# A change to a kernel

A Trainium2 kernel in raw Bass. Each change is traced through the code before it is run; then its result is given, and at the end why.

## The inputs

From the reference program:

~~~python
kernel_name = 'mk_prb_d1_jaxref_r4_21e582'
~~~

The reference program's inputs, by name, type and shape:

~~~text
L0_attn_x: float32 [4, 1024, 256]
L0_attn_Wq: float32 [256, 256]
L0_attn_bq: float32 [256]
L0_attn_Wk: float32 [256, 256]
L0_attn_bk: float32 [256]
L0_attn_Wv: float32 [256, 256]
L0_attn_bv: float32 [256]
L0_attn_Wo: float32 [256, 256]
L0_attn_bo: float32 [256]
L0_ffn_Wr: float32 [256, 8]
L0_ffn_W1: float32 [8, 256, 1024]
L0_ffn_b1: float32 [8, 1024]
L0_ffn_W2: float32 [8, 1024, 256]
L0_ffn_b2: float32 [8, 256]
~~~

## The kernel

This version passes the check below. Parts that the changes do not touch are left out, as marked.

~~~python
from contextlib import ExitStack
import concourse.bass as bass
from concourse import mybir
F32 = mybir.dt.float32
BF16 = mybir.dt.bfloat16
F32R = mybir.dt.float32r
I32 = mybir.dt.int32
U32 = mybir.dt.uint32
ALU = mybir.AluOpType
ACT = mybir.ActivationFunctionType
AX_X = mybir.AxisListType.X
RADD = bass.bass_isa.ReduceOp.add
P = 128
B, S, D = 4, 1024, 256
H, DH = 16, 16
E, DI = 8, 1024
TOK = B * S
TILES = TOK // P
CAP = 2 * TOK // E
KC = D // P
BLK = 512
NBLK = TOK // BLK
BT = BLK // P
HG = 4
GROUPS = B * H // HG
QT = S // P
HALF = S // 2
VW = 32
TERMS = ((0, 0), (0, 1), (1, 0), (0, 2), (2, 0), (1, 1))
SROWS = DH * len(TERMS)
MROWS = 3
ROW = D + E + 1
# ... lines 33 to 37 left out
SCALE = float(D) ** -0.5
NOWHERE = 100000.0
def build(nc, a, out):
    with ExitStack() as top:
        xrow = nc.dram_tensor("xrow", (TOK, ROW), F32, kind="Internal").ap()
        slots_dram = nc.dram_tensor("slot_rows", (E * CAP, ROW), F32, kind="Internal").ap()
        qs_dram = nc.dram_tensor("q_parts", (3, GROUPS, 2 * HG, DH, HALF), BF16, kind="Internal").ap()
        ks_dram = nc.dram_tensor("k_parts", (3, GROUPS, 2 * HG, DH, HALF), BF16, kind="Internal").ap()
        v_dram = nc.dram_tensor("v_groups", (GROUPS, P, QT, HG * VW), F32, kind="Internal").ap()
        keep = Keep(nc, top)
        with ExitStack() as inner:
            stacks = Stacks(nc, inner, qs_dram, ks_dram, v_dram)
            with ExitStack() as ctx:
                norm_stage(nc, ctx, a, keep, stacks, xrow, qs_dram, ks_dram, v_dram)
            with ExitStack() as ctx:
                attention_stage(nc, ctx, keep, stacks, xrow, slots_dram)
        with ExitStack() as inner:
            given = ExpertLoads(nc, inner, a, slots_dram)
            with ExitStack() as ctx:
                project_stage(nc, ctx, a, keep, given, out)
            with ExitStack() as ctx:
                expert_stage(nc, ctx, keep, given, out)
class Keep:
    def __init__(self, nc, ctx):
        def sb(name, shape, dt):
            return ctx.enter_context(nc.sbuf_tensor(name, shape, dt))
        self.ident = sb("ident", [P, P], F32)
        self.identb = sb("identb", [P, P], BF16)
        self.slot = sb("slot", [P, TILES, E], U32)
# ... lines 67 to 73 stand in the diff
        self.tot = sb("tot", [P, E], F32)
        self.wo = sb("wo", [P, KC, D], F32)
        self.bo = sb("bo", [P, D], F32)
        self.psum = ctx.enter_context(nc.psum_tensor("psum", [P, 8, 512], F32))
class Stacks:
    def __init__(self, nc, ctx, qs_dram, ks_dram, v_dram):
        def sb(name, shape, dt=F32):
            return ctx.enter_context(nc.sbuf_tensor(name, shape, dt))
        self.qst = sb("qst", [P, 2, 2, HG, HALF], BF16)
        self.kst = sb("kst", [P, 2, 2, HG, HALF], BF16)
        self.vgr = sb("vgr", [P, 2, QT, HG * VW])
        self.landed = [ctx.enter_context(nc.semaphore("in_stack0")), ctx.enter_context(nc.semaphore("in_stack1"))]
        self.qs_dram, self.ks_dram, self.v_dram = qs_dram, ks_dram, v_dram
    def load(self, sp, g, par):
        for r, (pq, pk) in enumerate(TERMS):
            rows = slice(r * DH, (r + 1) * DH)
            sp.dma_start(self.qst[rows, par, :, :, :].rearrange("r h j s -> r (h j) s"),
                         self.qs_dram[pq, g].rearrange("q r s -> r q s")).then_inc(self.landed[par], 16)
            sp.dma_start(self.kst[rows, par, :, :, :].rearrange("r h j s -> r (h j) s"),
                         self.ks_dram[pk, g].rearrange("q r s -> r q s")).then_inc(self.landed[par], 16)
        sp.dma_start(self.vgr[:, par, :, :], self.v_dram[g]).then_inc(self.landed[par], 16)
class ExpertLoads:
    NL = 3
    def __init__(self, nc, ctx, a, slots_dram):
        def sb(name, shape, dt=F32):
            return ctx.enter_context(nc.sbuf_tensor(name, shape, dt))
        def sem(name):
            return ctx.enter_context(nc.semaphore(name))
        self.w1 = sb("w1", [P, KC, DI])
        self.w2 = sb("w2", [P, FC, D])
        self.b1 = sb("b1", [P, 2, FC])
        self.b2 = sb("b2", [P, 2, D])
        self.rows = sb("rows", [P, 2, ST, ROW])
# ... lines 107 to 121 left out
class Search:
    def __init__(self, ctx, nc, name):
        def sb(what, shape, dt=F32):
            return ctx.enter_context(nc.sbuf_tensor(name + what, shape, dt))
        self.cand = sb("cand", [P, E], I32)
        self.gain = sb("gain", [P, E], I32)
        self.diff = sb("diff", [P, TILES, E])
        self.tree = sb("tree", [P, TILES, E])
        self.took = sb("took", [P, E])
        self.s_step = ctx.enter_context(nc.semaphore(name + "step"))
def find_threshold(pool, keep, search, first_bit, end_bit):
    STEPS = 13
    cand, gain, diff, tree, took, s_step = search.cand, search.gain, search.diff, search.tree, search.took, search.s_step
    thr, tot = keep.thr, keep.tot
    with pool.Fori(first_bit, end_bit) as i:
# ... lines 137 to 139 left out
        bit_i = keep.bits_i[:, bass.ds(i, 1), :].rearrange("p o e -> p (o e)")
        bit_f = keep.bits_f[:, bass.ds(i, 1), :].rearrange("p o e -> p (o e)")
        chained(pool.tensor_tensor(cand[:, :], thr[:, :], bit_i, ALU.add), 1)
        chained(pool.tensor_tensor(diff[:, :, :], keep.prob[:, :, :],
                                   cand[:, :].bitcast(F32).unsqueeze(1).to_broadcast([P, TILES, E]),
                                   ALU.subtract), 2)
        chained(pool.tensor_scalar(tree[:, :, :], diff[:, :, :], 0.0, None, ALU.is_ge), 3)
        chained(pool.tensor_tensor(tree[:, 0:16, :], tree[:, 0:16, :], tree[:, 16:32, :], ALU.add), 4)
        chained(pool.tensor_tensor(tree[:, 0:8, :], tree[:, 0:8, :], tree[:, 8:16, :], ALU.add), 5)
        chained(pool.tensor_tensor(tree[:, 0:4, :], tree[:, 0:4, :], tree[:, 4:8, :], ALU.add), 6)
        chained(pool.tensor_tensor(tree[:, 0:2, :], tree[:, 0:2, :], tree[:, 2:4, :], ALU.add), 7)
        chained(pool.tensor_tensor(tree[:, 0, :], tree[:, 0, :], tree[:, 1, :], ALU.add), 8)
        chained(pool.partition_all_reduce(tot[:, :], tree[:, 0, :], P, RADD), 9)
        chained(pool.tensor_scalar(took[:, :], tot[:, :], float(CAP), None, ALU.is_ge), 10)
        chained(pool.tensor_tensor(took[:, :], took[:, :], bit_f, ALU.mult), 11)
        chained(pool.tensor_copy(gain[:, :], took[:, :]), 12)
        chained(pool.tensor_tensor(thr[:, :], thr[:, :], gain[:, :], ALU.add), 13)
        pool.sem_inc(s_step, -STEPS)
def norm_stage(nc, ctx, a, keep, stacks, xrow, qs_dram, ks_dram, v_dram):
    def sb(name, shape, dt=F32):
        return ctx.enter_context(nc.sbuf_tensor(name, shape, dt))
    def sem(name):
# ... lines 162 to 168 stand in the diff
    std = sb("std", [P, 2, BT])
    rstd = sb("rstd", [P, 2, BT])
    xt = sb("xt", [P, 2, KC, BLK])
    xnt = sb("xnt", [P, KC, TOK])
    wvr = sb("wvr", [P, KC, D + E])
# ... lines 174 to 180 stand in the diff
    lexp = sb("lexp", [P, 2, BT, E])
# ... lines 182 to 188 stand in the diff
    qsw = sb("qsw", [P, 2, BLK])
    qc = sb("qc", [P, 2, BLK])
    qsn = sb("qsn", [P, 2, BLK])
# ... lines 192 to 198 stand in the diff
    s_bits = sem("s_bits")
    s_x = [sem("s_x0"), sem("s_x1")]
    s_stat = sem("s_stat")
    s_soft = sem("s_soft")
    s_var = sem("s_var")
    s_std = sem("s_std")
    s_xn = sem("s_xn")
    s_tr = sem("s_tr")
    s_xt = sem("s_xt")
    s_xnt = sem("s_xnt")
    s_vr = sem("s_vr")
    s_v = sem("s_v")
# ... lines 211 to 218 stand in the diff
    s_pq = sem("s_pq")
    s_qb = sem("s_qb")
    s_rope = sem("s_rope")
    s_q1 = sem("s_q1")
    s_r1 = sem("s_r1")
    s_q2 = sem("s_q2")
# ... lines 225 to 234 stand in the diff
        def _(sp):
            sp.dma_start(keep.ident[:, :], a["c_ident"]).then_inc(s_w, 16)
            for kc in range(KC):
                rows = slice(kc * P, (kc + 1) * P)
                sp.dma_start(wvr[:, kc, 0:D], a["Wv"][rows, :]).then_inc(s_w, 16)
                sp.dma_start(wvr[:, kc, D:D + E], a["Wr"][rows, :]).then_inc(s_w, 16)
            sp.dma_start(bv[:, :], a["bv"].partition_broadcast(P)).then_inc(s_w, 16)
            def load_x(i, k):
                sp.dma_start(xin[:, k, :, :], x_blocks[i * 2 + k]).then_inc(s_x[k], 16)
# ... lines 244 to 272 stand in the diff
                        for m in range(KC):
                            r = (n * 2 + q) * KC + m
                            k = r % 2
                            sp.wait_ge(s_q3, b * 8 + (r + 1))
                            for g in range(2):
                                sp.dma_start(q_blocks[q][b, m, n, g],
                                             parts[g * HG * DH:(g + 1) * HG * DH, k, :, :]).then_inc(s_qst[k], 16)
# ... lines 280 to 291 stand in the diff
            pool.dma_start(bits_i[:, :, :], a["c_bits"].partition_broadcast(P)).then_inc(s_bits, 16)
            pool.memset(ones[:, :], 1.0).then_inc(s_pool, 1)
            pool.iota(tid_i[:, :], [[P, TILES]], 0, channel_multiplier=1).then_inc(s_pool, 1)
# ... lines 295 to 315 stand in the diff
                for t in range(BT):
                    dve.bn_stats(stats[:, k, t, :], xin[:, k, t, :]).then_inc(s_stat, 1)
                dve.wait_ge(s_stat, BT)
                for t in range(BT):
                    dve.bn_aggr(mean_var[:, k, t, :], stats[:, k, t, :]).then_inc(s_stat, 1)
                dve.wait_ge(s_stat, 2 * BT)
                dve.tensor_scalar(var_eps[:, k, :], mean_var[:, k, :, 1], EPS, None, ALU.add).then_inc(s_var, 1)
            def normalise(i, k, n):
                dve.wait_ge(s_std, n + 1)
# ... lines 325 to 339 stand in the diff
                dve.wait_ge(s_soft, 1)
                dve.tensor_tensor(lsh[:, k, :, :], lg[:, k, :, :],
                                  lmax[:, k, :].unsqueeze(2).to_broadcast([P, BT, E]), ALU.subtract).then_inc(s_sh, 1)
            def probabilities(n, k):
                dve.wait_ge(s_ex, n + 1)
                dve.tensor_reduce(lsum[:, k, :], lexp[:, k, :, :], AX_X, ALU.add).then_inc(s_soft, 1)
                dve.wait_ge(s_soft, 2)
# ... lines 347 to 363 stand in the diff
            statistics(0, 0)
            normalise(0, 0, 0)
            statistics(0, 1)
            with dve.Fori(0, NBLK // 2 - 1) as i:
                blocks(i, False)
            blocks(NBLK // 2 - 1, True)
            swap = [j ^ 1 for j in range(32)]
            for k in range(2):
                dve.wait_ge(s_store[k], 16)
            def turn(n, r):
                k = r % 2
                pos = slice(BLK * (r // 4), BLK * (r // 4) + BLK)
                dve.wait_ge(s_qb, n + 3)
                dve.tensor_tensor(qc[:, k, :], qb[:, k, :], cos[:, pos], ALU.mult).then_inc(s_dve, 1)
                dve.stream_shuffle(qsw[:, k, :], qb[:, k, :], swap).then_inc(s_dve, 1)
            def rotate(n, r):
                k = r % 2
                pos = slice(BLK * (r // 4), BLK * (r // 4) + BLK)
                dve.wait_ge(s_dve, n * 3 + 2)
                dve.tensor_tensor(qsn[:, k, :], qsw[:, k, :], sin[:, pos], ALU.mult).then_inc(s_dve, 1)
                dve.wait_ge(s_dve, n * 3 + 3)
                dve.tensor_tensor(qr[:, k, :], qc[:, k, :], qsn[:, k, :], ALU.add).then_inc(s_rope, 1)
# ... lines 386 to 404 left out
        def _(act):
            act.sem_inc(s_xnt, 1)
            act.sem_inc(s_qb, 2)
            def turned(n, k):
                act.wait_ge(s_tr, n * 2 + 1)
                act.copy(xt[:, k, 0, :], ps[:, k * 2, :]).then_inc(s_xt, 1)
                act.wait_ge(s_tr, n * 2 + 2)
                act.copy(xt[:, k, 1, :], ps[:, k * 2 + 1, :]).then_inc(s_xt, 1)
            def kept(n, k):
                for kc in range(KC):
                    act.copy(xnt[:, kc, bass.ds(n * BLK, BLK)], ps[:, k * 2 + kc, :]).then_inc(s_xnt, 1)
            def blocks(i, last):
                for k in range(2):
# ... lines 418 to 421 left out
                    act.activation(lexp[:, k, :, :], lsh[:, k, :, :], ACT.Exp).then_inc(s_ex, 1)
# ... lines 423 to 431 left out
            act.copy(xt[:, 0, 0, :], ps[:, 0, :]).then_inc(s_xt, 1)
            act.wait_ge(s_tr, 2)
            act.copy(xt[:, 0, 1, :], ps[:, 1, :]).then_inc(s_xt, 1)
            for kc in range(KC):
                act.copy(xnt[:, kc, 0:BLK], ps[:, kc, :]).then_inc(s_xnt, 1)
            with act.Fori(0, NBLK // 2 - 1) as i:
                blocks(i, False)
            blocks(NBLK // 2 - 1, True)
            for q in range(2):
                act.wait_ge(s_qst[q], 16)
            def biased(n, r):
                k, q, m = r % 2, r // 2 % 2, r % 2
                act.wait_ge(s_pq, n + 1)
                act.activation(qb[:, k, :], ps[:, k, :], ACT.Identity, bias=bqk[:, q, m:m + 1]).then_inc(s_qb, 1)
# ... lines 446 to 448 left out
                    n = b * 8 + r
                    act.wait_ge(s_rope, n + 1)
                    act.wait_ge(s_qst[k], b * 128 + (32 * (r // 2) + 16))
                    act.copy(parts[:, k, 0, :], qr[:, k, :]).then_inc(s_q1, 1)
                    if not (last and r >= 6):
                        biased(n + 2, (r + 2) % 8)
                    act.wait_ge(s_r1, n + 1)
                    act.copy(parts[:, k, 1, :], rest[:, k, :]).then_inc(s_q2, 1)
            for r in range(2):
                biased(r, r)
            with act.Fori(0, B - 1) as b:
                products(b, False)
            products(B - 1, True)
        @block.tensor
        def _(pe):
            pe.wait_ge(s_w, 16 * NW)
            def turn(n, k):
# ... lines 466 to 472 stand in the diff
                    n = i * 2 + k
                    pe.wait_ge(s_xt, n * 2 + 2)
                    pe.wait_ge(s_v, n + 1)
                    for t in range(BT):
# ... lines 477 to 483 stand in the diff
                        turn(n + 1, 1 - k)
            pe.wait_ge(s_xn, 1)
            turn(0, 0)
            with pe.Fori(0, NBLK // 2 - 1) as i:
                blocks(i, False)
# ... lines 489 to 494 stand in the diff
                    for kc in range(KC):
                        last = pe.matmul(ps[:, k, :], wqk[:, q, kc, m * P:(m + 1) * P],
                                         xnt[:, kc, bass.ds(b * S + blk * BLK, BLK)],
                                         start=(kc == 0), stop=(kc == KC - 1))
                    last.then_inc(s_pq, 1)
def attention_stage(nc, ctx, keep, stacks, xrow, slots_dram):
    def sb(name, shape, dt=F32):
        return ctx.enter_context(nc.sbuf_tensor(name, shape, dt))
    def sem(name):
        return ctx.enter_context(nc.semaphore(name))
    ps = keep.psum
    SB, TB, OB = 0, 4, 6
    qst, kst, vgr, in_stack = stacks.qst, stacks.kst, stacks.vgr, stacks.landed
    pt = sb("pt", [P, 2, HG, HALF])
    mx = sb("mx", [P, 2, HG, QT // 2])
    negm = sb("negm", [P, 2, 2 * MROWS, HG, QT // 2], BF16)
    mrest = sb("mrest", [P, 2, HG, QT // 2])
    mrow = sb("mrow", [MROWS * HG * QT // 2, 2, P], BF16)
    osb = sb("osb", [P, 2, HALF])
    den = sb("den", [P, 2, QT // 2, HG])
    stage = sb("stage", [P, 2, ROW])
    where = sb("where", [P, 2, E], U32)
    prob, thr, tot = keep.prob, keep.thr, keep.tot
    diff = sb("a_diff", [P, TILES, E])
    mask = sb("mask", [P, 2, TILES, E], BF16)
    inside = sb("inside", [P, 2, TILES, E])
    off0 = sb("off0", [P, 2, TILES, E])
    off1 = sb("off1", [P, 2, TILES, E])
    rank = sb("rank", [P, 2, TILES, E])
    fits = sb("fits", [P, TILES, E])
    slot_f = sb("slot_f", [P, TILES, E])
    slot_t = sb("slot_t", [P, TILES, E])
# ... lines 527 to 531 left out
    s_const = sem("a_const")
# ... lines 533 to 554 left out
    with nc.Block() as block:
        @block.sync
        def _(sp):
            def put_max(g, par, half):
                sp.wait_ge(mrow_ready, g * 2 + (half + 1))
                n = HG * QT // 2
                for part in range(MROWS):
                    sp.dma_start(qst[SROWS + part:SROWS + part + 1, par, half, :, :].rearrange("o j (q t) -> o (j q) t", t=P),
                                 mrow[part * n:(part + 1) * n, half, :]).then_inc(mrow_in[half], 16)
            stacks.load(sp, 1, 1)
            put_max(0, 0, 0)
            put_max(0, 0, 1)
            def group(g, par):
                put_max(g + 1, 1 - par, 0)
                sp.wait_ge(pv_done, g * UNITS + UNITS)
                stacks.load(sp, g + 2, par)
# ... lines 571 to 577 left out
        def _(pool):
            rows = xrow.rearrange("(t p) c -> t p c", p=P)
# ... lines 580 to 583 left out
            done = [0]
            def chain(instruction):
                done[0] += 1
                instruction.then_inc(s_slot, 1)
                pool.wait_ge(s_slot, done[0])
            find_threshold(pool, keep, search, FIRST_BITS, BITS)
            chain(pool.tensor_tensor(diff[:, :, :], prob[:, :, :],
                                     thr[:, :].bitcast(F32).unsqueeze(1).to_broadcast([P, TILES, E]), ALU.subtract))
# ... lines 592 to 595 left out
            for shift in (1, 2, 4, 8, 16):
                chain(pool.tensor_copy(dst[:, :, 0:shift, :], src[:, :, 0:shift, :]))
                chain(pool.tensor_tensor(dst[:, :, shift:TILES, :], src[:, :, shift:TILES, :],
                                         src[:, :, 0:TILES - shift, :], ALU.add))
                src, dst = dst, src
            chain(pool.tensor_tensor(rank[:, :, :, :], src[:, :, :, :], inside[:, :, :, :], ALU.add))
            above = dst
            chain(pool.tensor_tensor(above[:, 0, 0, :], rank[:, 0, TILES - 1, :], mask[:, 0, TILES - 1, :], ALU.add))
            chain(pool.affine_select(out=above[:, 0, 1, :], in_=above[:, 0, 0, :], compare_op=ALU.is_ge, fill=0.0,
                                     base=-(P - 1), pattern=[[0, E]], channel_multiplier=1))
            chain(pool.partition_all_reduce(tot[:, :], above[:, 0, 1, :], P, RADD))
            chain(pool.tensor_tensor(rank[:, 1, :, :], rank[:, 1, :, :],
                                     tot[:, :].unsqueeze(1).to_broadcast([P, TILES, E]), ALU.add))
            chain(pool.tensor_scalar(fits[:, :, :], rank[:, 1, :, :], float(CAP), None, ALU.is_lt))
            chain(pool.tensor_tensor(fits[:, :, :], fits[:, :, :], mask[:, 1, :, :], ALU.mult))
            for e in range(E):
                chain(pool.tensor_scalar(rank[:, :, :, e], rank[:, :, :, e], float(CAP * e) - NOWHERE, None, ALU.add))
            chain(pool.tensor_tensor(slot_f[:, :, :], rank[:, 0, :, :], mask[:, 0, :, :], ALU.mult))
            chain(pool.tensor_tensor(slot_t[:, :, :], rank[:, 1, :, :], fits[:, :, :], ALU.mult))
            chain(pool.tensor_tensor(slot_f[:, :, :], slot_f[:, :, :], slot_t[:, :, :], ALU.add))
            chain(pool.tensor_scalar(keep.slot[:, :, :], slot_f[:, :, :], NOWHERE, None, ALU.add))
            def scatter(i, par):
                pool.tensor_copy(where[:, par, :], keep.slot[:, bass.ds(i * 2 + par, 1), :].rearrange("p o e -> p (o e)"))\
# ... lines 619 to 621 left out
                pool.sem_inc(s_where, -1)
                for e in range(E):
                    pool.indirect_dma_start(
                        out=slots_dram[:, :], out_offset=bass.IndirectOffsetOnAxis(ap=where[:, par, e:e + 1], axis=0),
                        in_=stage[:, par, :], in_offset=None, bounds_check=E * CAP - 1, oob_is_err=False,
                    ).then_inc(sent[par], 16)
            with pool.Fori(0, TILES // 2 - 1) as i:
                for par in range(2):
                    scatter(i, par)
                for par in range(2):
                    pool.wait_ge(sent[par], i * (16 * E) + 16 * E)
                    pool.sem_inc(s_freed, 1)
                    load(i * 2 + (par + 2), par)
            for par in range(2):
                scatter(TILES // 2 - 1, par)
            for par in range(2):
                pool.wait_ge(sent[par], TILES // 2 * E * 16)
        @block.tensor
        def _(pe):
            def scores_t(g, par, u, half_turn):
                half, kt = u // QT, u % QT
                for j in range(HG):
                    n = g * (UNITS * HG) + (u * HG + j)
# ... lines 645 to 648 left out
                    pe.matmul(ps[:, TB + j % 2, :], kst[0:SROWS + MROWS, par, kt // 4, j, kt % 4 * P:(kt % 4 + 1) * P],
                              qst[0:SROWS + MROWS, par, half, j, :],
                              start=True, stop=True).then_inc(st_ready, 1)
                    yield
            def scores(g, par, s):
                qt, j = s // HG, s % HG
                n = g * (QT * HG) + s
                if not (isinstance(g, int) and n < 2):
                    pe.wait_ge(max_done, n - 1)
                for half in range(2):
                    last = pe.matmul(ps[:, SB + 2 * (s % 2) + half, :], qst[0:SROWS, par, qt // 4, j, qt % 4 * P:(qt % 4 + 1) * P],
                                     kst[0:SROWS, par, half, j, :], start=True, stop=True)
                last.then_inc(s_ready, 1)
            def outputs(g, par, u):
                half, kt = u // QT, u % QT
                if kt == 0:
                    pe.wait_ge(mrow_ready, g * 2 + (half + 1))
                pe.wait_ge(exp_done, g * (UNITS * HG) + (u + 1) * HG)
                for j in range(HG):
                    last = pe.matmul(ps[VW * j:VW * (j + 1), OB + half, :], vgr[:, par, kt, VW * j:VW * (j + 1)],
                                     pt[:, u % 2, j, :], start=(kt == 0), stop=(kt == QT - 1))
                last.then_inc(pv_done, 1)
            def turn_max(g, half):
                n = MROWS * HG * QT // 2
                pe.wait_ge(neg_ready, g * 2 + (half + 1))
                pe.transpose(ps[0:2 * n, OB + half, 0:P // 2].bitcast(BF16),
                             negm[:, half, :, :, :].rearrange("p a j q -> p (a j q)"), keep.identb[:, :]).then_inc(neg_t, 1)
            def turn_outputs(g, half):
                pe.wait_ge(o_copied, g * 2 + (half + 1))
                for t in range(QT // 2):
                    last = pe.transpose(ps[:, OB + half, t * P:(t + 1) * P], osb[:, half, t * P:(t + 1) * P],
                                        keep.ident[:, :])
                last.then_inc(o_t, 1)
# ... lines 682 to 688 stand in the diff
            turn_max(0, 0)
            for _ in scores_t(0, 0, 0, 0):
                pass
            def tiles_of_scores(g, par, u, first, last):
                if u >= LAG and not last:
                    return [(g + 1, 1 - par, 2 * (u - LAG) + n) for n in range(2)]
                if u < LAG and not first:
                    return [(g, par, 2 * (u + UNITS - LAG) + n) for n in range(2)]
                return []
            def group(g, par, turns, first, last):
                for u in range(UNITS):
                    tiles = tiles_of_scores(g, par, u, first, last)
                    if u == LAG and not last:
                        pe.wait_ge(in_stack[1 - par], turns * (16 * NLOAD) + 16 * NLOAD)
                    if u + 1 < UNITS:
                        ahead = scores_t(g, par, u + 1, 0)
                    else:
# ... lines 706 to 725 left out
                    if first and u == UNITS - 2:
                        pe.wait_ge(mrow_ready, 3)
                        pe.wait_ge(s_mask, 2)
                        count(keep.upper)
                    if first and u == UNITS - 1:
                        pe.wait_ge(s_ins, 2)
                        count(keep.ones)
# ... lines 733 to 740 left out
        def _(act):
            def rows_of_max(g, half):
                n = MROWS * HG * QT // 2
# ... lines 744 to 746 left out
                act.copy(mrow[:, half, :], ps[0:n, OB + half, 0:P // 2].bitcast(BF16)).then_inc(mrow_ready, 1)
            def copy_outputs(g, half):
# ... lines 749 to 751 left out
                act.copy(osb[:, half, :], ps[:, OB + half, :]).then_inc(o_copied, 1)
            def group(g, first, last):
                for u in range(UNITS):
                    if not (first and u < 2):
                        act.wait_ge(pv_done, g * UNITS + (u - 1))
                    for j in range(HG):
                        act.wait_ge(st_ready, g * (UNITS * HG) + (u * HG + j + 1))
                        act.activation(pt[:, u % 2, j, :], ps[:, TB + j % 2, :], ACT.Exp, scale=SCALE).then_inc(exp_done, 1)
                    if u == 1 and not first:
                        copy_outputs(g - 1, 1)
                    if u == TURN_B + 1:
                        rows_of_max(g, 1)
                    if u == QT + 1:
                        copy_outputs(g, 0)
                    if u == TURN_A + 1 and not last:
                        rows_of_max(g + 1, 0)
            rows_of_max(0, 0)
            group(0, True, False)
            with act.Fori(0, GROUPS - 2) as i:
                group(i + 1, False, False)
            group(GROUPS - 1, False, True)
# ... lines 773 to 782 stand in the diff
                dve.tensor_reduce(mx[:, qt // 4, j, qt % 4:qt % 4 + 1], ps[:, SB + 2 * (s % 2):SB + 2 * (s % 2) + 2, :]
                                  .rearrange("p b n -> p (b n)"), AX_X, ALU.max).then_inc(max_done, 1)
            def split_max(g, half):
                m = mx[:, half, :, :]
                dve.wait_ge(max_done, g * (QT * HG) + (half + 1) * (QT * HG // 2))
                if not (isinstance(g, int) and g == 0):
                    dve.wait_ge(neg_t, g * 2 + (half - 1))
                at = g * 6 + 3 * half
                dve.tensor_scalar(negm[:, half, 0, :, :], m, -1.0, None, ALU.mult).then_inc(split, 1)
                dve.wait_ge(split, at + 1)
                dve.scalar_tensor_tensor(out=mrest[:, half, :, :], in0=m, scalar=-1.0, in1=negm[:, half, 0, :, :],
                                         op0=ALU.mult, op1=ALU.subtract).then_inc(split, 1)
                dve.wait_ge(split, at + 2)
                dve.tensor_copy(negm[:, half, 1, :, :], mrest[:, half, :, :]).then_inc(split, 1)
                dve.wait_ge(split, at + 3)
                dve.tensor_tensor(negm[:, half, 2, :, :], mrest[:, half, :, :], negm[:, half, 1, :, :],
                                  ALU.subtract).then_inc(neg_ready, 1)
            def normalise(pair, par, half):
                g = pair * 2 + par
                o = ps[:, OB + half, :].rearrange("p (t j w) -> p t j w", t=QT // 2, j=HG)
                dve.wait_ge(o_t, g * 2 + (half + 1))
                dve.reciprocal(den[:, half, :, :], o[:, :, :, DH]).then_inc(o_rec, 1)
                dve.wait_ge(o_rec, g * 2 + (half + 1))
                where_to = keep.heads[:, bass.ds(pair, 1), half * (QT // 2):(half + 1) * (QT // 2),
                                      par * HG * DH:(par + 1) * HG * DH]
                dve.tensor_tensor(where_to.rearrange("p o t (j d) -> p (o t) j d", j=HG), o[:, :, :, 0:DH],
                                  den[:, half, :, :].unsqueeze(3).to_broadcast([P, QT // 2, HG, DH]),
                                  ALU.mult).then_inc(o_norm, 1)
            for s in range(QT * HG):
# ... lines 812 to 814 left out
            def group(pair, par, first, last):
                g = pair * 2 + par
                for u in range(UNITS):
# ... lines 818 to 830 left out
                    if first and u == UNITS - 1:
                        counts = ps[:, OB, :].rearrange("p (m t e) -> p m t e", m=2, t=TILES)
# ... lines 833 to 835 left out
                        for m in range(2):
                            dve.tensor_copy(off0[:, m, 1:TILES, :], counts[:, m, 0:TILES - 1, :]).then_inc(s_ins, 1)
# ... lines 838 to 843 left out
def project_stage(nc, ctx, a, keep, given, out):
    def sb(name, shape, dt=F32):
        return ctx.enter_context(nc.sbuf_tensor(name, shape, dt))
    def sem(name):
        return ctx.enter_context(nc.semaphore(name))
    ps = keep.psum
    PB = 4
    xres = sb("xres", [P, 2, PB, D])
    base = sb("base", [P, 2, PB, D])
    fin = sb("fin", [P, 2, PB, D])
# ... lines 854 to 866 left out
    with nc.Block() as block:
        @block.sync
        def _(sp):
            sp.dma_start(keep.wo[:, :, :], a["Wo"].rearrange("(c p) n -> p c n", p=P)).then_inc(stored[0], 16)
            sp.dma_start(keep.bo[:, :], a["bo"].partition_broadcast(P)).then_inc(stored[1], 16)
# ... lines 872 to 889 left out
        def _(pool):
            with pool.Fori(0, B) as b:
                for q in range(QT):
                    pool.wait_ge(s_ht, b * QT + (q + 1))
                    pool.sem_inc(s_seen, 1)
                    pool.tensor_copy(turn[:, q % 2, :, :],
                                     keep.heads[:, bass.ds(b * KC, KC), q, :]).then_inc(s_turn, 1)
        @block.tensor
        def _(pe):
            def turn_tile(b, q):
                pe.wait_ge(s_turn, b * QT + (q + 1))
                pe.wait_ge(s_hc, b * QT + (q + 1))
                for kc in range(KC):
                    last = pe.transpose(ps[:, q % 2, kc * P:(kc + 1) * P], turn[:, q % 2, kc, :], keep.ident[:, :])
                last.then_inc(s_ht, 1)
            def product(b, q):
# ... lines 906 to 908 left out
                for kc in range(KC):
                    last = pe.matmul(ps[:, 2 + k, 0:D], ht[:, k, kc, :], keep.wo[:, kc, :],
                                     start=(kc == 0), stop=(kc == KC - 1))
                last.then_inc(s_y, 1)
            pe.sem_inc(s_ht, 2)
            pe.sem_inc(s_y, 2)
# ... lines 915 to 925 left out
        def _(act):
            act.sem_inc(s_hc, 2)
            with act.Fori(0, B) as b:
                for q in range(QT):
# ... lines 930 to 932 left out
                    act.copy(ht[:, k, :, :].rearrange("p c n -> p (c n)"), ps[:, k, 0:KC * P]).then_inc(s_hc, 1)
        @block.vector
        def _(dve):
            dve.sem_inc(s_fin, 2)
            dve.wait_ge(stored[1], 16)
            with dve.Fori(0, B) as b:
                for h in range(2):
                    dve.wait_ge(in_x[h], b * 16 + 16)
                    dve.tensor_tensor(base[:, h, :, :], xres[:, h, :, :],
                                      keep.bo[:, :].unsqueeze(1).to_broadcast([P, PB, D]), ALU.add).then_inc(s_base, 1)
                    dve.wait_ge(s_base, b * 2 + (h + 1))
                    dve.wait_ge(stored[h], b * 16 + 16)
                    for t in range(PB):
                        q = h * PB + t
                        dve.wait_ge(s_y, b * QT + (q + 3))
                        dve.tensor_tensor(fin[:, h, t, :], ps[:, 2 + q % 2, 0:D], base[:, h, t, :], ALU.add).then_inc(s_fin, 1)
def expert_stage(nc, ctx, keep, given, out):
    def sb(name, shape, dt=F32):
        return ctx.enter_context(nc.sbuf_tensor(name, shape, dt))
    def sem(name):
        return ctx.enter_context(nc.semaphore(name))
    ps = keep.psum
# ... lines 955 to 958 left out
    w2h = sb("w2_high", [P, FC, D], F32R)
    w2l = sb("w2_low", [P, FC, D], F32R)
# ... lines 961 to 967 left out
    ysum = sb("ysum", [P, 2, D])
    yout = sb("yout", [P, ST, D])
# ... lines 970 to 988 left out
    OUT = (4, 5, 2, 3)
    out_rows = out.rearrange("b s d -> (b s) d")
    with nc.Block() as block:
# ... lines 992 to 1011 left out
        def _(pool):
            def low(part, whole, high, ready):
                pool.tensor_tensor(part, whole, high.bitcast(F32), ALU.subtract).then_inc(ready, 1)
            pool.sem_inc(adds_done, 1)
            pool.wait_ge(w1h_ready, 1)
            low(w1l[:, :, :], w1[:, :, :], w1h[:, :, :], w1l_ready)
            def expert(e, k, last):
# ... lines 1019 to 1024 left out
                pool.sem_inc(s_seen, 1)
                for t in range(ST):
                    pool.wait_ge(y_out, e * ST + (t + 1))
                    pool.sem_inc(s_seen, 1)
                    pool.indirect_dma_start(
                        out=out_rows, out_offset=bass.IndirectOffsetOnAxis(ap=ids[:, k, t:t + 1], axis=0),
                        in_=yout[:, t, :], in_offset=None, bounds_check=TOK - 1, compute_op=ALU.add,
                    ).then_inc(added, 16)
                pool.wait_ge(added, e * (16 * ST) + 16 * ST)
                pool.sem_inc(adds_done, 1)
            experts(pool, expert)
        @block.tensor
        def _(pe):
            def turn_rows(e, k, first):
                pe.wait_ge(in_rows[k], 16 * NL if first else (e - k) * (8 * NL) + 16 * NL)
                for b in range(4):
                    kc, half = b // 2, b % 2
# ... lines 1042 to 1045 left out
                    for t in range(4):
                        last = pe.transpose(ps[:, TURN[b], t * P:(t + 1) * P],
                                            rows[:, k, half * 4 + t, kc * P:(kc + 1) * P], keep.ident[:, :])
                    last.then_inc(turned, 1)
            pe.sem_inc(y_ready, 1)
            turn_rows(0, 0, True)
            def expert(e, k, last):
                pe.wait_ge(w1l_ready, e + 1)
                pe.wait_ge(x_in, e * 4 + 4)
                for f in range(FC):
# ... lines 1056 to 1059 left out
                    parts = [(w, x, kc) for w, x in ((w1h, xh), (w1h, xl), (w1l, xh)) for kc in range(KC)]
                    for n, (w, x, kc) in enumerate(parts):
                        for half in range(2):
                            done = pe.matmul(ps[:, 2 * (f % 2) + half, :], w[:, kc, chunk],
                                             x[:, kc, half * 512:(half + 1) * 512],
                                             start=(n == 0), stop=(n == len(parts) - 1))
                    done.then_inc(h_ready, 1)
# ... lines 1067 to 1069 left out
                def outputs(t, chunks):
                    slots = slice(t * P, (t + 1) * P)
                    for f in chunks:
                        if t == 0:
                            pe.wait_ge(h_parts, e * FC + (f + 3))
                        for n, (h, w) in enumerate(((hh, w2h), (hh, w2l), (hl, w2h))):
                            done = pe.matmul(ps[:, OUT[t % 4], 0:D], h[:, f, slots], w[:, f, :],
                                             start=(f == 0 and n == 0), stop=(f == FC - 1 and n == 2))
                    if FC - 1 in chunks:
                        done.then_inc(y_ready, 1)
# ... lines 1080 to 1089 left out
        def _(act):
            act.sem_inc(h_in, 2)
            act.wait_ge(in_w1, 16)
            act.copy(w1h[:, :, :], w1[:, :, :]).then_inc(w1h_ready, 1)
            def expert(e, k, last):
# ... lines 1095 to 1097 left out
                for f in range(FC):
                    act.wait_ge(h_ready, e * FC + (f + 1))
                    act.wait_ge(h_parts, e * FC + (f + 1))
                    act.activation(hidden[:, f % 2, :].rearrange("p (b n) -> p b n", b=2),
                                   ps[:, 2 * (f % 2):2 * (f % 2) + 2, :],
# ... lines 1103 to 1108 left out
        def _(dve):
            def split_rows(e, first):
                for b in range(4):
                    kc, half = b // 2, b % 2
                    at = slice(half * 512, (half + 1) * 512)
                    dve.wait_ge(turned, b + 1 if first else e * 4 + (b + 1))
                    dve.tensor_copy(xh[:, kc, at], ps[:, TURN[b], :]).then_inc(x_high, 1)
                    dve.wait_ge(x_high, b + 1 if first else e * 4 + (b + 1))
                    dve.tensor_tensor(xl[:, kc, at], ps[:, TURN[b], :], xh[:, kc, at].bitcast(F32),
                                      ALU.subtract).then_inc(x_in, 1)
            dve.sem_inc(y_sum, 4)
            dve.sem_inc(h_parts, 2)
            split_rows(0, True)
            def expert(e, k, last):
                dve.wait_ge(in_rows[k], (e - k) * (8 * NL) + 16 * NL)
                dve.tensor_copy(gain[:, k, :], rows[:, k, :, bass.ds(e + D, 1)].rearrange("p t o -> p (t o)"))
                dve.tensor_copy(ids[:, k, :], rows[:, k, :, ROW - 1]).then_inc(s_ids, 1)
# ... lines 1126 to 1134 left out
                for t in range(ST):
                    dve.wait_ge(y_ready, e * ST + (t + 2))
                    dve.tensor_tensor(ysum[:, t % 2, :], ps[:, OUT[t % 4], 0:D], b2[:, k, :], ALU.add).then_inc(y_sum, 1)
# ... lines 1138 to 1140 left out
                    dve.tensor_scalar(yout[:, t, :], ysum[:, t % 2, :], gain[:, k, t:t + 1], None,
                                      ALU.mult).then_inc(y_out, 1)
            experts(dve, expert)
_NAMES = {"x": "L0_attn_x", "Wq": "L0_attn_Wq", "bq": "L0_attn_bq", "Wk": "L0_attn_Wk", "bk": "L0_attn_bk",
          "Wv": "L0_attn_Wv", "bv": "L0_attn_bv", "Wo": "L0_attn_Wo", "bo": "L0_attn_bo", "Wr": "L0_ffn_Wr",
          "W1": "L0_ffn_W1", "b1": "L0_ffn_b1", "W2": "L0_ffn_W2", "b2": "L0_ffn_b2"}
def constants(np):
    freq = (np.float32(1.0) / np.float32(10000.0) ** (np.arange(0, DH, 2, dtype=np.float32) / np.float32(DH))).astype(np.float32)
    angle = (np.arange(S, dtype=np.float32)[None, :] * freq[:, None]).astype(np.float32)
    angle = np.tile(np.repeat(angle, 2, axis=0), (P // DH, 1))
# ... lines 1151 to 1154 left out
def kernel(**inputs):
# ... lines 1156 to 1168 left out
    out = nc.dram_tensor("out_0", (B, S, D), _mybir.dt.float32, kind="ExternalOutput").ap()
# ... lines 1170 to 1172 left out
~~~

## The check

Each version is built for the chip and then run in the instruction-level simulator with its race detector on. The run must end, and the outputs must be finite and agree with the reference within bounds. A version can fail by a data race, a semaphore race, a deadlock, NaN or inf, wrong values, a read of memory that it has not written, or a refusal by the build. The simulator fills memory that was never written with NaN and refuses most reads of bytes that still belong to an earlier tile.

## Change 1, to the kernel above

~~~diff
--- before.py
+++ after.py
@@ -67,7 +67,8 @@
         self.heads = sb("heads", [P, GROUPS // 2, QT, 2 * HG * DH], F32)
         self.upper = sb("upper", [P, P], BF16)
         self.ones = sb("ones", [P, P], BF16)
-        self.prob = sb("prob", [P, TILES, E], F32)
+        self.tail = sb("tail", [P, TILES, E + 1], F32)
+        self.prob = self.tail[:, :, 0:E]
         self.thr = sb("thr", [P, E], I32)
         self.bits_i = sb("bits_i", [P, BITS, E], I32)
         self.bits_f = sb("bits_f", [P, BITS, E], F32)
@@ -162,7 +163,7 @@
         return ctx.enter_context(nc.semaphore(name))
     ps = keep.psum
     xin = sb("xin", [P, 2, BT, D])
-    row = sb("row", [P, 2, BT, ROW])
+    xn = sb("xn", [P, 2, BT, D])
     stats = sb("stats", [P, 2, BT, 6])
     mean_var = sb("mean_var", [P, 2, BT, 2])
     var_eps = sb("var_eps", [P, 2, BT])
@@ -174,7 +175,7 @@
     wqk = sb("wqk", [P, 2, KC, D])
     bqk = sb("bqk", [P, 2, KC])
     bv = sb("bv", [P, D])
-    vst = sb("vst", [P, 2, BT, H, VW])
+    vst = sb("vst", [P, 2, H // HG, BT, HG, VW])
     lg = sb("lg", [P, 2, BT, E])
     lmax = sb("lmax", [P, 2, BT])
     lsh = sb("lsh", [P, 2, BT, E])
@@ -182,7 +183,6 @@
     lsum = sb("lsum", [P, 2, BT])
     lrec = sb("lrec", [P, 2, BT])
     tid_i = sb("tid_i", [P, TILES], I32)
-    tid = sb("tid", [P, TILES])
     cos = sb("cos", [P, S])
     sin = sb("sin", [P, S])
     qb = sb("qb", [P, 2, BLK])
@@ -192,7 +192,7 @@
     qr = sb("qr", [P, 2, BLK])
     rest = sb("rest", [P, 2, BLK])
     parts = sb("parts", [P, 2, 3, BLK], BF16)
-    upper, ones, thr, tot, prob = keep.upper, keep.ones, keep.thr, keep.tot, keep.prob
+    upper, ones, thr = keep.upper, keep.ones, keep.thr
     bits_i, bits_f = keep.bits_i, keep.bits_f
     search = Search(ctx, nc, "early_")
     s_w = sem("s_w")
@@ -211,8 +211,9 @@
     s_sh = sem("s_sh")
     s_ex = sem("s_ex")
     s_prob = sem("s_prob")
-    s_row = sem("s_row")
     s_store = [sem("s_store0"), sem("s_store1")]
+    s_vst = [sem("s_vst0"), sem("s_vst1")]
+    s_tail = sem("s_tail")
     s_pool = sem("s_pool")
     s_const = sem("s_const")
     s_one = sem("s_one")
@@ -225,10 +226,10 @@
     s_q3 = sem("s_q3")
     s_dve = sem("s_dve")
     s_qst = [sem("s_qst0"), sem("s_qst1")]
-    NW = 8
+    NW = 6
     x_blocks = a["x"].rearrange("b (n t p) d -> (b n) p t d", p=P, t=BT)
-    row_blocks = xrow.rearrange("(n t p) c -> n p t c", p=P, t=BT)
-    v_blocks = v_dram.rearrange("(b g) p (n t) c -> b n p t g c", g=H // HG, t=BT)
+    row_blocks = xrow[:, 0:D].rearrange("(n t p) c -> n p t c", p=P, t=BT)
+    v_blocks = v_dram.rearrange("(b g) p (n t) c -> b n p g (t c)", g=H // HG, t=BT)
     q_blocks = [t.rearrange("a (b m g) (n j) r s -> b m n g (j r) a s", b=B, m=KC, n=S // BLK) for t in (qs_dram, ks_dram)]
     with nc.Block() as block:
         @block.sync
@@ -244,29 +245,34 @@
             for k in range(2):
                 load_x(0, k)
             for q, (w, b) in enumerate((("Wq", "bq"), ("Wk", "bk"))):
-                sp.dma_start(wqk[:, q, :, :], a[w].rearrange("(c p) n -> p c n", p=P)).then_inc(s_w, 16)
+                sp.dma_start(wqk[:, q, :, :], a[w].rearrange("(c p) n -> p c n", p=P)).then_inc(s_vst[q], 16)
                 sp.dma_start(bqk[:, q, :], a[b]).then_inc(s_qst[q], 16)
             sp.dma_start(cos[:, :], a["c_cos"]).then_inc(s_store[0], 16)
             sp.dma_start(sin[:, :], a["c_sin"]).then_inc(s_store[1], 16)
-            def store_block(b, k):
-                sp.wait_ge(s_row, 1)
-                sp.sem_inc(s_row, -1)
-                sp.dma_start(row_blocks[b * 2 + k], row[:, k, :, :]).then_inc(s_store[k], 16)
-                for g in range(H // HG):
-                    sp.dma_start(v_blocks[b, k, :, :, g, :],
-                                 vst[:, k, :, g * HG:(g + 1) * HG, :].rearrange("p t h w -> p t (h w)")).then_inc(s_store[k], 16)
+            def store_xn(i, k):
+                sp.dma_start(row_blocks[i * 2 + k], xn[:, k, :, :]).then_inc(s_store[k], 16)
+            def store_v(b, k):
+                sp.wait_ge(s_v, b * 2 + (k + 2))
+                sp.dma_start(v_blocks[b, k], vst[:, k, :, :, :, :].rearrange("p g t h w -> p g (t h w)")).then_inc(s_vst[k], 16)
             sp.wait_ge(s_xn, 1)
+            store_xn(0, 0)
             load_x(1, 0)
             with sp.Fori(0, NBLK // 2 - 2) as i:
                 for k in range(2):
                     sp.wait_ge(s_xn, i * 2 + (k + 2))
+                    store_xn(i + k, 1 - k)
                     load_x(i + (1 + k), 1 - k)
-                    store_block(i, k)
-            sp.wait_ge(s_xn, NBLK - 2)
-            load_x(NBLK // 2 - 1, 1)
-            for i in range(NBLK // 2 - 2, NBLK // 2):
-                for k in range(2):
-                    store_block(i, k)
+                    store_v(i, k)
+            for n in range(NBLK - 4, NBLK):
+                if n + 1 < NBLK:
+                    sp.wait_ge(s_xn, n + 2)
+                    store_xn((n + 1) // 2, (n + 1) % 2)
+                if n + 3 < NBLK:
+                    load_x((n + 3) // 2, (n + 3) % 2)
+                store_v(n // 2, n % 2)
+            sp.wait_ge(s_const, 2)
+            sp.wait_ge(s_prob, NBLK)
+            sp.dma_start(xrow[:, D:ROW].rearrange("(t p) c -> p t c", p=P), keep.tail[:, :, :]).then_inc(s_tail, 16)
             def store_parts(b):
                 for n in range(S // BLK):
                     for q in range(2):
@@ -280,12 +286,13 @@
             with sp.Fori(0, B - 1) as b:
                 store_parts(b)
             for k in range(2):
-                sp.wait_ge(s_store[k], NBLK // 2 * 5 * 16 + 16)
+                sp.wait_ge(s_vst[k], NBLK // 2 * 16 + 16)
                 sp.wait_ge(s_qst[k], 4 * 2 * 16 + 16)
             stacks.load(sp, 0, 0)
             store_parts(B - 1)
+            sp.wait_ge(s_tail, 16)
             for k in range(2):
-                sp.wait_ge(s_store[k], NBLK // 2 * 5 * 16 + 16)
+                sp.wait_ge(s_store[k], NBLK // 2 * 16 + 16)
                 sp.wait_ge(s_qst[k], B * 4 * 2 * 16 + 16)
         @block.gpsimd
         def _(pool):
@@ -295,21 +302,23 @@
             pool.wait_ge(s_pool, 2)
             pool.affine_select(out=upper[:, :], in_=ones[:, :], compare_op=ALU.is_gt, fill=0.0, base=0,
                                pattern=[[1, P]], channel_multiplier=-1).then_inc(s_const, 1)
-            pool.tensor_copy(tid[:, :], tid_i[:, :]).then_inc(s_const, 1)
+            pool.tensor_copy(keep.tail[:, :, E], tid_i[:, :]).then_inc(s_const, 1)
             pool.wait_ge(s_w, 16 * NW)
             pool.wait_ge(s_bits, 16)
             pool.tensor_copy(keep.identb[:, :], keep.ident[:, :]).then_inc(s_const, 1)
             pool.tensor_copy(bits_f[:, :, :], bits_i[:, :, :]).then_inc(s_const, 1)
             pool.memset(thr[:, :], 0).then_inc(s_const, 1)
             pool.wait_ge(s_const, 5)
-            pool.wait_ge(s_prob, 2 * NBLK)
+            pool.memset(stacks.kst[SROWS:P, :, :, :, :], 1.0).then_inc(s_const, 1)
+            pool.wait_ge(s_const, 6)
+            pool.wait_ge(s_prob, NBLK)
             find_threshold(pool, keep, search, 0, FIRST_BITS)
         @block.vector
         def _(dve):
-            dve.memset(vst[:, :, :, :, :], 1.0).then_inc(s_one, 1)
+            dve.memset(vst[:, :, :, :, :, :], 1.0).then_inc(s_one, 1)
             dve.sem_inc(s_v, 1)
             dve.wait_ge(s_one, 1)
-            dve.wait_ge(s_const, 5)
+            dve.wait_ge(s_const, 2)
             dve.wait_ge(s_w, 16 * NW)
             def statistics(i, k):
                 dve.wait_ge(s_x[k], i * 16 + 16)
@@ -325,15 +334,17 @@
                 dve.reciprocal(rstd[:, k, :], std[:, k, :]).then_inc(s_stat, 1)
                 dve.wait_ge(s_stat, 2 * BT + 1)
                 dve.sem_inc(s_stat, -(2 * BT + 1))
-                dve.wait_ge(s_store[k], i * 80 + 16)
+                dve.wait_ge(s_store[k], i * 16 + 16)
                 for t in range(BT):
-                    last = dve.tensor_scalar(row[:, k, t, 0:D], xin[:, k, t, :], mean_var[:, k, t, 0:1],
+                    last = dve.tensor_scalar(xn[:, k, t, :], xin[:, k, t, :], mean_var[:, k, t, 0:1],
                                              rstd[:, k, t:t + 1], ALU.subtract, ALU.mult)
                 last.then_inc(s_xn, 1)
-            def values(n, k):
-                dve.wait_ge(s_vr, n + 1)
-                dve.tensor_tensor(vst[:, k, :, :, 0:DH], ps[:, 4:4 + BT, 0:D].rearrange("p t (h d) -> p t h d", h=H),
-                                  bv[:, :].rearrange("p (h d) -> p h d", h=H).unsqueeze(1).to_broadcast([P, BT, H, DH]), ALU.add)
+            def values(n, i, k):
+                dve.wait_ge(s_vst[k], i * 16 + 16)
+                for t in range(BT):
+                    dve.wait_ge(s_vr, n * BT + (t + 1))
+                    dve.tensor_tensor(vst[:, k, :, t, :, 0:DH], ps[:, 4 + t, 0:D].rearrange("p (g h d) -> p g h d", g=H // HG, d=DH),
+                                      bv[:, :].rearrange("p (g h d) -> p g h d", g=H // HG, d=DH), ALU.add)
                 dve.tensor_copy(lg[:, k, :, :], ps[:, 4:4 + BT, D:D + E]).then_inc(s_v, 1)
                 dve.wait_ge(s_v, n + 2)
                 dve.tensor_reduce(lmax[:, k, :], lg[:, k, :, :], AX_X, ALU.max).then_inc(s_soft, 1)
@@ -347,17 +358,14 @@
                 dve.reciprocal(lrec[:, k, :], lsum[:, k, :]).then_inc(s_soft, 1)
                 dve.wait_ge(s_soft, 3)
                 dve.sem_inc(s_soft, -3)
-                dve.tensor_tensor(row[:, k, :, D:D + E], lexp[:, k, :, :],
+                dve.tensor_tensor(keep.tail[:, bass.ds(n * BT, BT), 0:E], lexp[:, k, :, :],
                                   lrec[:, k, :].unsqueeze(2).to_broadcast([P, BT, E]), ALU.mult).then_inc(s_prob, 1)
-                dve.tensor_tensor(prob[:, bass.ds(n * BT, BT), :], lexp[:, k, :, :],
-                                  lrec[:, k, :].unsqueeze(2).to_broadcast([P, BT, E]), ALU.mult).then_inc(s_prob, 1)
-                dve.tensor_copy(row[:, k, :, ROW - 1], tid[:, bass.ds(n * BT, BT)]).then_inc(s_row, 1)
             def blocks(i, last):
                 for k in range(2):
                     n = i * 2 + k
                     if not (last and k == 1):
                         normalise(i + k, 1 - k, n + 1)
-                    values(n, k)
+                    values(n, i, k)
                     if not last:
                         statistics(i + 1, k)
                     probabilities(n, k)
@@ -466,7 +474,7 @@
                 for kc in range(KC):
                     for t in range(BT):
                         last = pe.transpose(ps[:, k * 2 + kc, t * P:(t + 1) * P],
-                                            row[:, k, t, kc * P:(kc + 1) * P], keep.ident[:, :])
+                                            xn[:, k, t, kc * P:(kc + 1) * P], keep.ident[:, :])
                     last.then_inc(s_tr, 1)
             def blocks(i, last):
                 for k in range(2):
@@ -477,7 +485,7 @@
                         for kc in range(KC):
                             done = pe.matmul(ps[:, 4 + t, 0:D + E], xt[:, k, kc, t * P:(t + 1) * P],
                                              wvr[:, kc, :], start=(kc == 0), stop=(kc == KC - 1))
-                    done.then_inc(s_vr, 1)
+                        done.then_inc(s_vr, 1)
                     if not (last and k == 1):
                         pe.wait_ge(s_xn, n + 2)
                         pe.wait_ge(s_xnt, n * KC + 1)
@@ -489,6 +497,8 @@
             blocks(NBLK // 2 - 1, True)
             with pe.Fori(0, B) as b:
                 pe.wait_ge(s_xnt, KC * NBLK + 1)
+                for q in range(2):
+                    pe.wait_ge(s_vst[q], 16)
                 for r in range(8):
                     k, blk, q, m = r % 2, r // 4, r // 2 % 2, r % 2
                     pe.wait_ge(s_qb, b * 8 + (r + 1))
@@ -682,7 +692,6 @@
             def count(weights):
                 flat_mask = mask[:, :, :, :].rearrange("p m t e -> p (m t e)")
                 pe.matmul(ps[:, OB, :], weights[:, :], flat_mask, start=True, stop=True).then_inc(s_pre, 1)
-            pe.wait_ge(s_const, 2)
             pe.wait_ge(in_stack[0], 16 * NLOAD)
             for s in range(QT * HG):
                 scores(0, 0, s)
@@ -773,10 +782,9 @@
             copy_outputs(GROUPS - 1, 1)
         @block.vector
         def _(dve):
-            dve.memset(kst[SROWS:P, :, :, :, :], 1.0).then_inc(s_const, 1)
             dve.memset(negm[:, :, :, :, :], 0.0).then_inc(s_const, 1)
             dve.memset(off0[:, :, 0, :], 0.0).then_inc(s_ins, 1)
-            dve.wait_ge(s_const, 2)
+            dve.wait_ge(s_const, 1)
             def take_max(g, s):
                 qt, j = s // HG, s % HG
                 dve.wait_ge(s_ready, g * (QT * HG) + (s + 1))
~~~

### Trace

1. Hunks in order.
   - Keep: `prob` becomes the view `self.tail[:, :, 0:E]` of a new [P, 32, 9] tile.
   - norm_stage tiles: `row` becomes `xn` [P,2,BT,D]; `vst` is laid out [P,2,4,BT,4,32]; `tid` goes; `s_row` goes; `s_vst[2]` and `s_tail` arrive; `NW` 8 to 6.
   - Views: `row_blocks` covers `xrow[:, 0:D]`; `v_blocks` becomes "b n p g (t c)".
   - SP: Wq/Wk loads count on `s_vst[q]`; `store_xn` and `store_v` replace `store_block`; one tail DMA; new final waits.
   - Pool: token index goes into `keep.tail[:, :, E]`; `kst` memset moves here from attention; `s_prob` target NBLK.
   - DVE: waits on `s_const` 2, `s_store`, `s_vst`; per-tile `s_vr`; one probability write.
   - PE: reads `xn`; `s_vr` per tile; waits on `s_vst` before wqk.
   - Attention: PE wait on `s_const` 2 removed; DVE memset removed; DVE wait 1.

2. Weights count. `s_w` now gets ident 1, wvr 2 per kc times 2 = 4, bv 1: total 6, so 96 = 16 * NW. The two weight loads went to `s_vst`. This agrees.

3. `s_vst[k]` sequence. The weight load gives 16. `values(n, i, k)` waits for `i*16+16`: i=0 needs 16 (weights), i=1 needs 32, the store of block i-1 of that parity. `store_v(b, k)` is issued after `s_v >= b*2+k+2`. Could a store's partial increments mix with the weight load? The first `store_v(0,k)` is issued after `lg` of block n=k, which follows the DVE wait for 16 on `s_vst[k]`. So only one DMA is in flight per semaphore. Total 1+4 DMAs: 80 = `NBLK // 2 * 16 + 16` with NBLK = 8. It closes.

4. Does `s_v >= n+2` mean the `vst` writes landed? `sem_inc(s_v,1)`, then `tensor_copy(lg...)` increments on block n to n+2. The four adds into `vst` precede it on DVE without increments. DVE is strict FIFO and the removed code also let one add precede the same copy with that increment. An engine's in-order completion makes the later increment cover the adds; the same reliance is in `normalise`, where `last.then_inc(s_xn, 1)` covers four ops. The store in the old code waited on `s_row`, given by a still later copy, but the PE reading all four `row` tiles off `s_xn` shows the pattern.

5. `s_v` reaching PE: PE waits `s_v >= n+1` before overwriting banks 4..7 for block n; `lg` reading banks 4-7 gives n+1 after block n-1. Within block n, DVE now reads bank 4+t after `s_vr >= n*BT + t + 1` while PE writes bank 4+t+1: different banks, so no collision. `lg` reads all four after t=3's wait. PE increment now sits inside the t loop, 4 per block: 32 in total, matching `n * BT + (t + 1)`.

6. Stores of `xn`. `normalise(i,k,n)` waits `s_store[k] >= i*16+16`: i=0 needs cos/sin (16), i=1 needs `store_xn(0,k)`. The SP order: `s_xn>=1`, `store_xn(0,0)`, `load_x(1,0)`. Loop i=0..1: k=0 waits `s_xn >= 2`, `store_xn(0,1)`, `load_x(1,1)`, `store_v(0,0)`; k=1 waits 3, `store_xn(1,0)`, `load_x(2,0)`, `store_v(0,1)`. i=1: `s_xn>=4`, `store_xn(1,1)`, `load_x(2,1)`, `store_v(1,0)`; then 5, `store_xn(2,0)`, `load_x(3,0)`, `store_v(1,1)`. Tail n=4: waits 6, `store_xn(2,1)`, `load_x(3,1)`, `store_v(2,0)`; n=5: waits 7, `store_xn(3,0)`, `store_v(2,1)`; n=6: waits 8, `store_xn(3,1)`, `store_v(3,0)`; n=7: `store_v(3,1)`. Each block is stored once, and four loads per parity occur. `i + k` with 1-k gives (0,1) at i=0,k=0 and (1,0) at i=0,k=1, as needed.

7. Could SP order deadlock? DVE in blocks(0), k=0: `normalise(0,1,1)`, `values(0)`, `statistics(1,0)` needing `load_x(1,0)`, already issued; then `probabilities(0)`. k=1: `normalise(1,0,2)` needs `store_xn(0,0)`, issued; `values(1)`; `statistics(1,1)` needs `load_x(1,1)`, issued after `s_xn>=2`. SP then blocks at `store_v(0,0)` on `s_v>=2`, given in `values(0)`. Next `s_xn>=3` from normalise n=2. Then `store_v(0,1)` needs `values(1)`. DVE i=1,k=0: `normalise(1,1,3)` needs `store_xn(0,1)`; `values(2)` needs `s_vst[0]>=32` from `store_v(0,0)`; `statistics(2,0)` needs `load_x(2,0)`, issued before `store_v(0,1)`. No ring.

8. When is `xn` rewritten against PE's transposes? `normalise(1,0,2)` writes `xn[:,0]`, read by `turn(0,0)`. PE's ordering for that: DVE's new wait covers only the store DMA. In the old code, `s_store[k] >= i*80+16` required store_block(0,k), hence `s_row` of block 0, hence `s_vr` of block 0, hence turns finished. In the new code `store_xn(0,0)` needs only `s_xn>=1`. At `normalise(1,0,2)` DVE has already run `values(0)`, waiting `s_vr >= 4`, where PE's block-0 matmuls follow `turn(0,0)` in order and needed `s_xt`. So `turn(0)` is complete. For `normalise` n+1 it rewrites the buffer of block n-1, and `values(n-1)` precedes it. It closes by `s_vr`.

9. DVE final waits: `for k in range(2): dve.wait_ge(s_store[k], 16)` before cos/sin; already met. `s_store[k]` overlap: `store_xn(0,k)` is issued after `s_xn`, which followed the wait for 16. Later stores: `store_xn(1,0)` follows `s_xn>=3`, whose normalise waited 32. Each is alone in flight; the end 80 matches.

10. `keep.tail`. The Pool copies indices to column E, `s_const` 2. DVE writes columns 0:E into the same tile: disjoint bytes. SP waits `s_const >= 2` and `s_prob >= 8`. `s_const` first two increments: affine_select, tid copy; then identb, bits_f, thr on Pool. Is a count of 2 met by other increments? All are Pool in order; the memset and copies increment in order, so value 2 names the first two by the engine's completion order. The DVE wait drops from 5 to 2 as well, a value passed through while further increments come; a wait for ≥2 with a single incrementing engine is ordered here, as every increment of `s_const` is on a Pool compute instruction. Cores finish separately, but the instruction completion joins all eight.

11. Who needed `s_const` 5? DVE reads nothing Pool makes there, and identb is used in attention after a block end. Pool's `kst` memset: partitions 96:128, `[32,2,2,4,512]` bf16, start 96, 32 partitions: legal. `stacks.load(0,0)` writes rows 0..95: disjoint. The norm stage's Pool finishes before attention, whose Block boundary separates them; `qst` rows 96..98 come from put_max. Memset 8192 elements per partition on Pool happens before `find_threshold`, no `s_step` tie.

12. Does removal in attention lose a wait? PE's `s_const>=2` covered kst and negm. `scores` uses rows 0:96; `scores_t` uses 99 rows including ones, written in the norm stage. negm reaches PE through `neg_ready`, after DVE memset waited `s_const>=1`. Other users of `s_const` in lines left out cannot be checked, and the printed removal is consistent.

13. `prob` users: `keep.prob[:, :, :]` on an AP slices an AP; stride 9 words on Pool is legal. `prob` [P, 32, 8] in subtract: shapes hold. `tensor_copy(keep.tail[:, :, E], tid_i)` gives [P,32] both. `keep.prob` in attention is the same AP.

14. DMA shapes. `v_blocks[b, k]`: v_dram (32? GROUPS=16, P, 8, 128), "(b g) p (n t) c -> b n p g (t c)", t=4 contiguous with c: merges; [P, 4, 512]. The `vst` side rearranges g, (t h w) = [P, 4, 512]. `b` runs 0..3, n = 2: block n=2b+k is right as a batch has 2 blocks. Row-to-DRAM: `row_blocks` [128,4,256], stride ROW. Tail: `xrow[:, D:ROW]` [128, 32, 9], matching. Column D..D+E probabilities, last index: as `rows[..., ROW-1]` and `e + D` read.

15. `tensor_tensor` in `values`: out `vst[:, k, :, t, :, 0:DH]` is [P,4,4,16]; PSUM source [P,4,4,16]; bv likewise. Three free dims, one PSUM input. Legal. Value index h = g*4+hh agrees with `g * HG` before.

16. wqk: PE waits `s_vst[q] >= 16` before the products. But by then `s_vst` is racing upward with `store_v` increments. DVE waited 16 before store_v was issued, so ≥16 always means the weights landed. bqk on `s_qst`, unchanged. A semaphore-race rule could object to PE's wait being reached by other increments; all later DMAs are ordered after the first, so the value never reaches 16 otherwise.

17. Final: the mid wait on `s_vst` 80 precedes `stacks.load`, covering v. Tail stored before the block ends through `s_tail` 16, xrow through `s_store` 80. Space in norm_stage shrinks.

18. Forecast: no fault survives. The riskiest access is DVE rewriting `xn`, closed by `pe`'s `s_vr` count and the `s_store` wait. A residual doubt is the unprinted `s_const` users and the moved memset.

Verdict before the run: it passes the check (chance of passing: 79 in 100).

### Result

The version passed the check.

## Why change 1 passed

A near version failed with a data race:

~~~text
RaceCondition: Serialization hazard (Pool instruction with Q7 core 6 writing SBUF partitions 96-111 then Pool instruction with Q7 core 0 writing SBUF partitions 96-111): the earlier instruction is Pool instruction #13 and engine Pool is only synchronized with Pool instructions through #8 when the current instruction issues; two Q7 cores both reading, or both writing, the same 16 SBUF partitions at the same time can corrupt data and hang the Pool engine (seen on trn2 hardware). Make the Pool engine wait for the earlier instruction's completion before it issues the current one.
Earlier instruction:
[cut]
~~~

From that version to this one:

~~~diff
--- before.py
+++ after.py
@@ -309,4 +309,5 @@
             pool.tensor_copy(bits_f[:, :, :], bits_i[:, :, :]).then_inc(s_const, 1)
             pool.memset(thr[:, :], 0).then_inc(s_const, 1)
+            pool.wait_ge(s_const, 5)
             pool.memset(stacks.kst[SROWS:P, :, :, :, :], 1.0).then_inc(s_const, 1)
             pool.wait_ge(s_const, 6)
~~~

The place most easily broken is the `kst` memset moved from the vector engine to Pool. It is `pool.memset(stacks.kst[SROWS:P, :, :, :, :], 1.0)`, and SROWS is 16 * 6 = 96, so it writes partitions 96 to 127. The Pool instructions just before it, such as `bits_f` and `thr`, cover all 128 partitions from start 0.

The message states the deciding rule: two Q7 cores both writing, or both reading, the same 16 partitions at once can corrupt data and hang Pool. Cores are counted from the operand's start partition, so partitions 96-111 belong to core 6 in an operand starting at 0, but to core 0 in the memset. Program order does not hold core 0 back, as the Trainium skill's page "GPSIMD Engine Reference" says that consecutive Pool instructions are no barrier between cores.

The line that keeps it right is `pool.wait_ge(s_const, 5)` in front of the memset, which is the only line that the near version lacks. All five increments before it are Pool's own, so 5 means that those instructions have completed. The earlier writer in the message, #13, is likely the `thr` memset; the listing is cut. After the memset, `pool.wait_ge(s_const, 6)` holds back what follows.

On a chip. No chip run of this version is shown, and a pass in the simulator leaves that open.

The trace in hindsight. Step 11 came nearest: it checked the memset's partitions, legality and the buffer's other users, but never asked which Q7 cores write partitions 96-111 or named `pool.wait_ge(s_const, 5)` as the guard. Step 10 says only "Cores finish separately, but the instruction completion joins all eight". Step 18 names the `xn` rewrite as riskiest and lists the moved memset only as a residual doubt, without saying what could go wrong.

Step 14 queries 32 in "v_dram (32? GROUPS=16, P, 8, 128)" but settles on GROUPS = 4 * 16 / 4 = 16, which is right. Step 10's "All are Pool in order" also holds: each core takes the instructions in turn and completion joins all eight, so completions come in order although the cores' work on neighbouring instructions can overlap.

The pass settles, for the simulator, the doubt in step 12 about unprinted `s_const` users and that in step 16 about the shared `s_vst`.

To carry over. When a memset or copy moves to Pool with an operand that starts at a nonzero partition, check that Pool waits for completion of its neighbouring instructions on those partitions, since different Q7 cores may serve them.
